# A change to a kernel

A Trainium2 kernel in raw Bass. Each change is traced through the code before it is run; then its result is given, and at the end why.

## The inputs

The reference program's inputs, by name, type and shape:

~~~text
x: float32 [2, 2048, 512]
ctx_1024: float32 [2, 128, 512]
L0_xattn_Wq: float32 [512, 512]
L0_xattn_bq: float32 [512]
L0_xattn_Wk: float32 [512, 512]
L0_xattn_bk: float32 [512]
L0_xattn_Wv: float32 [512, 512]
L0_xattn_bv: float32 [512]
L0_xattn_Wo: float32 [512, 512]
L0_xattn_bo: float32 [512]
L0_ffn_router_w: float32 [16, 512]
L0_ffn_correction_bias: float32 [16]
L0_ffn_gate_w: float32 [16, 512, 128]
L0_ffn_up_w: float32 [16, 512, 128]
L0_ffn_down_w: float32 [16, 128, 512]
L0_ffn_shared_gate_w: float32 [1024, 512]
L0_ffn_shared_up_w: float32 [1024, 512]
L0_ffn_shared_down_w: float32 [512, 1024]
~~~

## The kernel

This version passes the check below. Parts that the changes do not touch are left out, as marked.

~~~python
from contextlib import ExitStack
import numpy as np
import concourse.bass as bass
from concourse import mybir
F32 = mybir.dt.float32
F16 = mybir.dt.float16
ALU = mybir.AluOpType
ACT = mybir.ActivationFunctionType
AX_X = mybir.AxisListType.X
P = 128
B, L, D = 2, 2048, 512
M = 128
TOP_K = int(2 * np.log(L))
E, H = 16, 128
# ... lines 15 to 17 left out
KC = D // P
S = B * L
T = S // P
TB = 4
NB = S // (P * TB)
BLK = P * TB
NA = L // P
PTW = M + L + M
EARLY = L - BLK
STEPS = (((0, L // 2), (L // 2, EARLY)), ((0, EARLY),))
# ... lines 28 to 37 left out
HALF = NB // B
# ... lines 39 to 48 left out
LAST = range(FIRST * SH, S // BLK * SH)
OLD = (6, 7, 7)
OUT_AT, IN_AT, QUARTER_AT = (10, 16, 22, 28), (36, 42, 48, 54), (60, 68, 76, 84)
OLD_IN = {-1: (0, 1), 0: (2, 3), 1: (4, 5), 2: (6, 7), 7: (8, 9), 9: (10, 11), 11: (12, 13), 12: (14, 15), 16: (16, 17), 18: (18, 19)}
X1_IN = {4: (24, 25), 5: (26, 27), 13: (28, 29), 14: (30, 31)}
# ... lines 54 to 59 stand in the diff
ROUND = 12582912.0
GONE = -3.0e38
C_ID, C_ONES, C_J0, C_J1, C_IS, C_T = 0, 128, 132, 260, 388, 516
C_END = C_T + NA * P
R_EXP, R_BLK, R_TRI = 0, E, E + COLUMNS
R_END = R_TRI + P
def constants():
# ... lines 67 to 69 left out
    c[:, C_ONES:C_ONES + 4] = [1, 1, 1, -1]
# ... lines 71 to 78 left out
    for a in range(NA):
# ... lines 80 to 96 left out
def build(nc, x, ctxT, wk, wqT, wv, wo, biases, bo, cb, routerT, gu_w, dn_w, const, const_r, out):
    with ExitStack() as ctx:
        def sem(name):
            return ctx.enter_context(nc.semaphore(name))
        KB = 1024
# ... lines 102 to 113 left out
        wk_sb, wq_sb = view(0, [KC, D]), view(8 * KB, [KC, D])
        wv_sb, wo_sb = view(16 * KB, [KC, D]), view(24 * KB, [KC, D])
        ctx_sb = view(32 * KB, [KC, B * M])
        kT, vT = view(36 * KB, [KC, B * M]), view(40 * KB, [KC, B * M])
# ... lines 118 to 123 left out
        skew_c = [view(o + 80 * KB, [L]), view(o + 88 * KB, [L])]
        skew_d = [view(o + 88 * KB, [L]), view(24 * KB, [L])]
# ... lines 126 to 129 left out
        vo = view(o1 + 10368, [B, D])
# ... lines 131 to 138 left out
        pt = [view(o2, [PTW]), view(o1, [PTW])]
        c_sb, c_t = view(o2 + 9216, [C_T]), view(o2 + 16 * KB, [NA * P])
# ... lines 141 to 187 left out
        bias_sb = little(3 * KC)
        bqk = little(B)
# ... lines 190 to 199 left out
        var8, std8, rstd8, nmr8 = ([by_block[:, (2 + i) * NB + q, :] for q in range(NB)] for i in range(4))
# ... lines 201 to 203 left out
        mirrored = little(2 * (NA + 1)).rearrange("p (v a) -> p v a", v=2)
        even_s = little(NA)
        even_w = little(2 * NA)
# ... lines 207 to 210 left out
        ones_row, spare, inv_b = row_of.bitcast(F32), little(1), little(B)
# ... lines 212 to 221 left out
        bank = [ctx.enter_context(nc.psum_tensor(f"bank{i}", [P, 512], F32)) for i in range(8)]
        bank16 = [bk[:, :].bitcast(F16) for bk in bank]
        pt_dram = nc.dram_tensor("pt_dram", [B, P, PTW], F32)
        g_dram = nc.dram_tensor("g_dram", [B, M + L], F32)
# ... lines 226 to 246 left out
        def skewed(b, start, pitch, first, end):
            return bass.AP(pt_dram, b * P * PTW + start + first, [[pitch, P], [1, end - first]])
        s_const, s_tables, s_kw2 = sem("identity_in"), sem("tables_in"), sem("wk_in_2")
        s_kw, s_qw, s_vw, s_ow = (sem(n) for n in ("wk_in", "wq_in", "wv_in", "wo_in"))
        s_x = [sem(f"x_in{q}") for q in range(NB)]
        s_misc = sem("router_in")
        s_mm, s_mm_sb = sem("projection_done"), sem("projection_saved")
        s_var, s_std, s_xn = sem("var_ready"), sem("std_ready"), sem("xn_ready")
        s_nmr, s_xna = sem("shift_ready"), sem("xn_ready_by_act")
        s_tp, s_tp_sb = sem("transposed"), sem("transposes_saved")
        s_pt, s_pt_sb = sem("pt_done"), sem("pt_saved")
        s_ptw = [sem(f"pt_written{b}") for b in range(B)]
        s_sk, s_sk2 = ([sem(f"skew_{part}_in{b}") for b in range(B)] for part in ("early", "late"))
        s_u, s_u_sb = sem("sums_done"), sem("sums_saved")
        s_ev, s_ev_sb = sem("even_done"), sem("even_saved")
        s_mT, s_mT_sb = sem("mean_done"), sem("mean_saved")
        s_cand, s_cand_in = sem("candidates_ready"), sem("candidates_in")
        s_best, s_exp = sem("best_ready"), sem("exp_done")
        s_list, s_list_in, s_tile_exp = sem("chosen_ready_by_tile"), sem("chosen_in_by_tile"), sem("tile_exp_done")
        s_total, s_inv = sem("total_spread"), sem("total_inverted")
        s_g, s_gw = sem("g_ready"), sem("g_written")
        s_xbo, s_warm = sem("x_plus_bo"), sem("zeros_ready")
        s_st = [sem("circulant_in0"), sem("circulant_in1")]
        s_at, s_x1, s_bn = sem("attention_done"), sem("x1_ready"), sem("bn_stats_done")
# ... lines 271 to 310 left out
        for k, olds in enumerate(OLD):
            turns += [(FIRST + k, (FIRST + k) * TB + t) for t in range(TB)]
            turns += [(FIRST + k, m) for m in range(sum(OLD[:k]), sum(OLD[:k + 1]))]
        of_block = [[n for n, (k, m) in enumerate(turns) if k == FIRST + b] for b in range(len(OLD))]
# ... lines 315 to 328 left out
        def _(sp):
            def x_in(q):
                sp.dma_start(x_sb[:, TB * q:TB * q + TB, :], x_rows[q]).then_inc(s_x[q], 16)
            sp.dma_start(bias_sb, biases).then_inc(s_kw, 16)
            sp.dma_start(ctx_sb, ctxT).then_inc(s_kw, 16)
            sp.dma_start(wk_sb[:, 0:KC // 2, :], wk[:, 0:KC // 2, :]).then_inc(s_kw, 16)
            sp.dma_start(wk_sb[:, KC // 2:KC, :], wk[:, KC // 2:KC, :]).then_inc(s_kw2, 16)
            x_in(0)
            sp.dma_start(wq_sb, wqT).then_inc(s_qw, 16)
            sp.dma_start(c_sb[:, 0:C_J0], const[:, 0:C_J0]).then_inc(s_const, 16)
            for q in range(1, HALF):
                x_in(q)
            sp.dma_start(c_sb[:, C_J0:C_T], const[:, C_J0:C_T]).then_inc(s_tables, 16)
            sp.dma_start(c_t, const[:, C_T:C_END]).then_inc(s_tables, 16)
            x_in(HALF)
            sp.dma_start(bo_sb, bo).then_inc(s_misc, 16)
            sp.dma_start(rt32, routerT).then_inc(s_misc, 16)
# ... lines 346 to 362 stand in the diff
                sp.dma_start(pt_dram[b][:, 0:M], pt[b][:, 0:M]).then_inc(s_ptw[b], 16)
                sp.wait_ge(s_ptw[b], 16 * (len(STEPS[b]) + 2))
                sp.dma_start(skew_c[b][:, EARLY - M:L], skewed(b, 2 * M - 1, PTW - 1, EARLY - M, L)).then_inc(s_sk2[b], 16)
                sp.dma_start(skew_d[b][:, EARLY:L], skewed(b, 1, PTW + 1, EARLY, L)).then_inc(s_sk2[b], 16)
                sp.dma_start(skew_d[b][:, 0:M], skewed(b, 1, PTW + 1, 0, M)).then_inc(s_sk2[b], 16)
            def candidates_in(b):
                sp.wait_ge(s_cand, b + 1)
                sp.dma_start(row_c[b][0:1, :].rearrange("o (a n) -> o a n", n=CW), cand[0:NA, :]).then_inc(s_cand_in, 16)
            def chosen_in(b):
                sp.wait_ge(s_list, b + 1)
                sp.dma_start(chosen_l[0:NA, :], row_l[b][0:1, :].rearrange("o (a n) -> o a n", n=CW + 1)
                             ).then_inc(s_list_in, 16)
            def delays(b):
                sp.wait_ge(s_g, b + 1)
                sp.dma_start(g_dram[b, M:M + L].rearrange("(a p) -> a p", p=P), weights[0:NA, :]).then_inc(s_gw, 16)
                sp.dma_start(g_dram[b:b + 1, 0:M], weights[NA - 1:NA, :]).then_inc(s_gw, 16)
                sp.wait_ge(s_gw, 32 * (b + 1))
            def circulant(k, j):
                sp.dma_start(st[j], bass.AP(g_dram, (k // (NB // B)) * (M + L) + k % (NB // B) * BLK + 1, [[1, P], [1, BLK]])
                             ).then_inc(s_st[j], 16)
            def x1_out(k):
                sp.wait_ge(s_x1, TB * (k + 1))
                sp.dma_start(x1_rows[k], x_sb[:, k * TB:k * TB + TB, :]).then_inc(s_x1w, 16)
            def second_norm_out(k, j):
                sp.wait_ge(*((s_hi, k) if k else (s_hi0, TB)))
                sp.dma_start(xr_rows[k][:, :, 0:D], hi16[j]).then_inc(s_xrw[j], 16)
                sp.wait_ge(*((s_lo, k) if k else (s_lo0, TB)))
                sp.dma_start(xr_rows[k][:, :, D:2 * D], lo16[j]).then_inc(s_xrw[j], 16)
            def next_circulant(k):
                sp.wait_ge(s_at, TB * (k - 1))
                circulant(k, k % 2)
            def turned(k, dst):
                sp.wait_ge(s_xrw[k % 2], 32 * (k // 2 + 1))
                return sp.dma_start_transpose(dst, xr_dram[k * BLK:(k + 1) * BLK, :])
# ... lines 397 to 399 left out
            def turned_in(k, dst):
                sp.wait_ge(s_xt, 16 * k)
                turned(k, dst).then_inc(s_xt, 16)
# ... lines 403 to 410 left out
                sp.dma_start(stage_r[j][:, 0:2 * D], item3(gu_w, SH + n)).then_inc(s_stage_r[j], 16)
                sp.dma_start(stage_r[j][:, 2 * D:3 * D], item3(dn_w, SH + n)).then_inc(s_stage_r[j], 16)
# ... lines 413 to 437 stand in the diff
            x1_out(2)
            chosen_in(1)
            delays(1)
            next_circulant(4)
            second_norm_out(2, 0)
            for_router(2)
            x1_out(3)
            next_circulant(5)
            sp.wait_ge(s_x1w, 16 * 4)
            x1_in(0)
            for n in range(3, NB):
                second_norm_out(n, n % 2)
# ... lines 450 to 454 left out
                if n + 3 < NB:
                    next_circulant(n + 3)
# ... lines 457 to 538 left out
            for n, (k, m) in enumerate(turns):
# ... lines 540 to 548 left out
        def _(pe):
            mm, turn = nc.tensor.matmul, nc.tensor.transpose
            def project(dst, lhs, rhs):
                for k in range(KC):
                    last = mm(dst, lhs(k), rhs(k), start=(k == 0), stop=(k == KC - 1))
                last.then_inc(s_mm, 1)
            def turn_first(q):
                for p, t in enumerate(ORDER):
                    pe.wait_ge(*((s_xn, 2 * q + t + 1) if t < 2 else (s_xna, 2 * q + t - 1)))
                    if q:
                        pe.wait_ge(s_tp_sb, (q - 1) * TB + p + 1)
                    if q == 4:
                        pe.wait_ge(s_mm_sb, 14)
# ... lines 562 to 567 stand in the diff
                    pe.wait_ge(s_pt_sb, q - 1)
                b = q // HALF
                for k in range(KC):
                    last = mm(bank[4 + q % 2][:, :], g_sb[:, k, b * M:b * M + M], xnT[q % 2][:, k, :],
                              start=(k == 0), stop=(k == KC - 1))
# ... lines 573 to 604 stand in the diff
                mm(e, c_sb[:, C_ID:C_ID + P], sums, start=True, stop=False)
                mm(e, c_sb[:, C_J0:C_J0 + P], mirrored[:, :, 0:NA], start=False, stop=False)
                mm(e, c_sb[:, C_J1:C_J1 + P], mirrored[:, :, 1:NA + 1], start=False, stop=True).then_inc(s_ev, 1)
            def mean_correlation(b):
                pe.wait_ge(s_ev_sb, 3 * (b + 1))
                m = bank[7][0:NA, 64:64 + P]
                mm(m, even_s, c_sb[:, C_IS:C_IS + P], start=True, stop=False)
                for a in range(NA):
                    last = mm(m, even_w[:, NA - a:2 * NA - a], c_t[:, a * P:a * P + P],
                              start=False, stop=(a == NA - 1))
                last.then_inc(s_mT, 1)
            def spread_total(b, dst):
                pe.wait_ge(s_exp, b + 1)
                mm(dst, ones_row[0:1, :], total[0:1, :], start=True, stop=True).then_inc(s_total, 1)
            def attention(n, t, b):
                mm(bank[b][:, :], st[n % 2][:, t * P:t * P + P], vo[:, n // HALF, :], start=True, stop=True
                   ).then_inc(s_at, 1)
            pe.wait_ge(s_warm, 1)
            for i in range(WARM):
                mm(bank[6][:, :], zeros[:, 0:P], zeros, start=True, stop=True)
            pe.wait_ge(s_kw, 48)
            for k in range(KC):
                if k == KC // 2:
                    pe.wait_ge(s_kw2, 16)
                for c in range(KC):
                    last = mm(bank[c][:, 0:M], wk_sb[:, k, c * P:c * P + P], column(ctx_sb, k, 0),
                              start=(k == 0), stop=(k == KC - 1))
                    if k == KC - 1:
                        last.then_inc(s_mm, 1)
            pe.wait_ge(s_mm_sb, 4)
            for k in range(KC):
                last = mm(bank[7][:, 2 * M:2 * M + 1], column(kT, k, 0), bias_sb[:, k:k + 1],
                          start=(k == 0), stop=(k == KC - 1))
            last.then_inc(s_mm, 1)
            pe.wait_ge(s_qw, 16)
            for c in range(KC):
                if c == 3:
                    pe.wait_ge(s_mm_sb, 5)
                project(bank[4 + c][:, 0:M], lambda k: wq_sb[:, k, c * P:c * P + P], lambda k: column(kT, k, 0))
            pe.wait_ge(s_const, 16)
            turn_first(0)
            pe.wait_ge(s_mm_sb, 9)
            second_k(0)
            second_k(1)
            turn_first(1)
            correlate(0)
            turn_first(2)
            correlate(1)
# ... lines 653 to 662 stand in the diff
            last.then_inc(s_mm, 1)
# ... lines 664 to 713 stand in the diff
                    for m, (xv, wp, c) in enumerate((xv, wp, c) for xv, wp in PARTS for c in range(KC)):
                        last = mm(bank[7][:, 256 + t * E:256 + t * E + E], rows[:, xv * KC + c, t * P:t * P + P],
                                  (rt_hi, rt_lo)[wp][:, c, :], start=(m == 0), stop=(m == 3 * KC - 1))
                last.then_inc(s_lg, 1)
            def shared_half(g, half):
                k, c = g // SH, g % SH
# ... lines 720 to 727 stand in the diff
                pe.wait_ge(s_shl, g + 1)
                if c == 0:
                    pe.wait_ge(s_x1s, g // SH * TB)
                for t in range(TB):
                    for n, (hv, wp) in enumerate(PARTS):
                        last = mm(bank[2 + t][:, :], s_hb[:, g % 2, hv, t * P:t * P + P], (dn_hi_s, dn_lo_s)[wp][:, c, :],
                                  start=(c == 0 and n == 0), stop=(c == SH - 1 and n == 2))
                last.then_inc(s_sd, 1)
            def places():
                pe.wait_ge(s_chosen, 1)
                mm(bank[6][:, :], tri16, chosen, start=True, stop=False)
                for t in range(T - 1, 1, -1):
                    mm(bank[6][:, t * E:T * E], ones16, chosen[:, 0:(T - t) * E], start=False, stop=False,
                       skip_group_check=True)
                mm(bank[6][:, :], ones16, chosen_after[:, 0:T * E], start=False, stop=True)
                for t in range(T):
                    last = mm(bank[7][:, 0:E], ones16, chosen[:, t * E:t * E + E], start=(t == 0), stop=(t == T - 1))
                last.then_inc(s_rank, 1)
            def tokens(tiles):
                for t in range(*tiles):
                    pe.wait_ge(s_hot, t + 1)
                    for i in range(TOP_E):
                        last = mm(bank[6][:, 0:COLUMNS], hot_row[t % 4][:, i, :], hot_blk[t % 4][:, i, :],
                                  start=(t == i == 0), stop=(t == T - 1 and i == TOP_E - 1))
                    last.then_inc(s_hot_used, 1)
            def next_attention(n, t):
                if t == 0:
                    pe.wait_ge(s_st[n % 2], 16 * (n // 2 + 1))
                pe.wait_ge(s_x1, n * TB + t)
                attention(n, t, 6)
            for g in range(FIRST * SH):
# ... lines 759 to 777 left out
                    places()
                if g:
# ... lines 780 to 789 stand in the diff
                if g:
                    shared_down(g - 1)
# ... lines 792 to 795 left out
                if g == 4:
                    pe.wait_ge(s_lgs, 2)
                    spread_total(1, bank[7][:, 200:201])
                if g in ROUTE:
# ... lines 800 to 803 left out
                    if n == 2:
                        pe.wait_ge(s_inv, 2)
# ... lines 806 to 823 left out
            def gate_up(s, e):
# ... lines 825 to 835 left out
                for n, (xv, wp, kc) in enumerate((xv, wp, kc) for xv, wp in PARTS for kc in range(KC)):
                    last = mm(bank[2 + j][:, 0:2 * H], rows[:, xv * KC + kc, :],
# ... lines 838 to 914 left out
        def _(act):
            A = nc.scalar.activation
            def save_pt(q):
                b, n = q // HALF, q % HALF
                act.wait_ge(s_pt, q + 1)
                src, bias = bank[4 + q % 2], bqk[:, b:b + 1]
                if n == 0:
                    A(pt[b][:, M + L:PTW], src[:, 0:M], ACT.Identity, bias=bias)
                if n == 3:
                    A(pt[b][:, 0:M], src[:, BLK - M:BLK], ACT.Identity, bias=bias)
                A(pt[b][:, M + n * BLK:M + (n + 1) * BLK], src[:, :], ACT.Identity, bias=bias).then_inc(s_pt_sb, 1)
            def first_std(q):
                act.wait_ge(s_var, q + 1)
                A(std8[q], var8[q], ACT.Sqrt).then_inc(s_std, 1)
            def normalise(q):
                act.wait_ge(s_nmr, q + 1)
                for t in (2, 3):
                    if q:
                        act.wait_ge(s_tp, (q - 1) * TB + TURN_AT[t] + 1)
                    A(xn[:, t, :], x_sb[:, q * TB + t, :], ACT.Identity, bias=nmr8[q][:, t:t + 1],
                      scale=rstd8[q][:, t:t + 1]).then_inc(s_xna, 1)
            def save_turned(q):
                if q >= 2:
                    act.wait_ge(s_pt, q - 1)
                for p, t in enumerate(ORDER):
                    act.wait_ge(s_tp, q * TB + p + 1)
                    A(xnT[q % 2][:, :, t * P:t * P + P], bank[t][:, :].rearrange("p (k n) -> p k n", k=KC), ACT.Copy
                      ).then_inc(s_tp_sb, 1)
            def save_columns(dst, c, b, src, bias):
                if bias is None:
                    op = A(dst[:, c, b * M:b * M + M], src, ACT.Copy)
                else:
                    op = A(dst[:, c, b * M:b * M + M], src, ACT.Identity, bias=bias_sb[:, bias * KC + c:bias * KC + c + 1])
                op.then_inc(s_mm_sb, 1)
            act.wait_ge(s_warm, 1)
            A(spare, zeros[:, 0:1], ACT.Sqrt)
            for c in range(KC):
                act.wait_ge(s_mm, c + 1)
                save_columns(kT, c, 0, bank[c][:, 0:M], 1)
            act.wait_ge(s_mm, 5)
            A(bqk[:, 0:1], bank[7][:, 2 * M:2 * M + 1], ACT.Copy).then_inc(s_mm_sb, 1)
            first_std(0)
            normalise(0)
            for c in range(KC):
                act.wait_ge(s_mm, 5 + c + 1)
                save_columns(g_sb, c, 0, bank[4 + c][:, 0:M], None)
            for q in range(1, HALF):
                first_std(q)
                save_turned(q - 1)
                normalise(q)
                if q >= 2:
                    save_pt(q - 2)
            save_turned(3)
            save_pt(2)
            first_std(4)
            normalise(4)
            save_pt(3)
            act.wait_ge(s_mm, 13)
# ... lines 973 to 987 stand in the diff
                    act.wait_ge(s_total, b)
                A(top_e[0:1, :], best[0:1, :], ACT.Exp, bias=negmax[0:1, :], accum_out=total[0:1, :]).then_inc(s_exp, 1)
            def tile_exp(b):
                act.wait_ge(s_list_in, 16 * (b + 1))
                if b:
                    act.wait_ge(s_gw, 32 * b)
                act.wait_ge(s_mT_sb, b + 1)
# ... lines 995 to 1009 stand in the diff
            def second_hi(k, j):
                act.wait_ge(s_xn2, TB * k)
                if k >= 2:
                    act.wait_ge(s_xrw[j], 32 * (k // 2))
                A(hi16[j], xn, ACT.Copy).then_inc(s_hi, 1)
            def save_logits(k):
                act.wait_ge(s_lg, k + 1)
                dst = early if k < 2 else scores
                A(dst[:, k * TB * E:k * TB * E + TB * E], bank[7][:, 256:256 + TB * E], ACT.Copy).then_inc(s_lgs, 1)
            def shared_weights_hi(n):
                j = stage_of(n)
                act.wait_ge(s_stage[j], 32 * (n // 2 % 2 + 1))
                if n == 0:
                    act.wait_ge(s_mm, 28)
                    act.wait_ge(s_lo0, TB)
                if n == 4:
                    act.wait_ge(s_u, 2)
# ... lines 1027 to 1035 stand in the diff
            act.wait_ge(s_sk[0], 64)
            act.wait_ge(s_sk2[0], 48)
# ... lines 1038 to 1052 stand in the diff
            def silu(g):
                act.wait_ge(s_sg, g + 1)
                act.wait_ge(s_sh32, g)
                A(s_silu, bank[0][:, :], ACT.Silu, scale=1.0 / WS).then_inc(s_ss, 1)
            def h_hi(g):
# ... lines 1058 to 1060 left out
                A(s_hb[:, g % 2, 0, :], s_h, ACT.Copy).then_inc(s_shh, 1)
            def routed_weights_hi(n):
                w = stage_r[n % 2]
                act.wait_ge(s_stage_r[n % 2], 32 * (n // 2 + 1))
                A(gu_hi_r[:, n, :], w[:, 0:2 * D], ACT.Copy, scale=WS)
                A(dn_hi_r[:, n, :], w[:, 2 * D:3 * D], ACT.Copy, scale=WS).then_inc(s_wrd_r, 1)
                act.wait_ge(s_wrd_r, n + 1)
                A(w, w, ACT.Copy, scale=WS).then_inc(s_whi_r, 1)
            converted = 0
            for g in range(FIRST * SH):
                if g - 1 in ROUTE:
                    save_logits(ROUTE[g - 1])
                if g == 3:
                    tile_exp(1)
                if g in NORM and g:
                    second_hi(NORM[g], NORM[g] % 2)
                if g == 0:
                    act.wait_ge(s_ptw[1], 48)
                silu(g)
                if g == 0:
                    second_hi(1, 1)
                if g - 1 in ATTEND:
                    second_std(ATTEND[g - 1])
                h_hi(g)
                if g == 2 * SH:
                    for src in (early, scores[:, 2 * TB * E:]):
                        at_col = 0 if src is early else 2 * TB * E
                        act.wait_ge(s_lgs, NB)
                        A(scores[:, at_col:at_col + src.shape[1]], src, ACT.Sigmoid, scale=1.0 / WS).then_inc(s_sig, 1)
# ... lines 1090 to 1101 left out
            def silu_hi(s, n):
# ... lines 1103 to 1106 left out
                A(r_silu[:, j, :], bank[2 + j][:, 0:P], ACT.Silu, scale=1.0 / WS).then_inc(s_rs, 1)
# ... lines 1108 to 1110 left out
                A(r_hb[:, j, 0, :], r_h[:, j, :], ACT.Copy).then_inc(s_rhh, 1)
            def save_y(s, n, before):
# ... lines 1113 to 1115 left out
                A(y_sb[n % 4], bank[6 + n % 2][:, :], ACT.Copy, scale=1.0 / WS).then_inc(s_ye, 1)
# ... lines 1117 to 1131 left out
            for n in LAST:
                act.wait_ge(s_sg, n + 1)
                act.wait_ge(s_sh32, n)
                A(s_silu, bank[GATE_UP[n % 2][0]][:, :], ACT.Silu, scale=1.0 / WS).then_inc(s_ss, 1)
                h_hi(n)
        @block.vector
        def _(dve):
            link = Links(dve, s_dve)
            V = nc.vector
            def save_sums(b):
                dve.wait_ge(s_u, b + 1)
                u = bank[4 if b else 6][:, 0:2 * NA].rearrange("p (a v) -> p v a", v=2)
                V.tensor_copy(sums, u).then_inc(s_u_sb, 1)
                V.tensor_copy(mirrored[:, :, 0:1], u[:, :, 0:1]).then_inc(s_u_sb, 1)
                V.tensor_copy(mirrored[:, :, 1:NA + 1], u[:, :, ::-1]).then_inc(s_u_sb, 1)
            def save_even(b):
                dve.wait_ge(s_ev, b + 1)
                V.tensor_copy(even_s, bank[7][:, 0:NA]).then_inc(s_ev_sb, 1)
                V.tensor_copy(even_w[:, 0:NA], bank[7][:, NA:2 * NA]).then_inc(s_ev_sb, 1)
                V.tensor_copy(even_w[:, NA:2 * NA], bank[7][:, NA:2 * NA]).then_inc(s_ev_sb, 1)
            def save_mean(b):
# ... lines 1153 to 1155 left out
                V.tensor_copy(meanT[0:NA, :], bank[7][0:NA, 64:64 + P]).then_inc(s_mT_sb, 1)
            def best_of_tiles(b):
                m, k = meanT[0:NA, :], masked[0:NA, :]
# ... lines 1159 to 1161 left out
                link.done(V.max(cand[0:NA, 0:8], m))
                link.done(V.match_replace(k, cand[0:NA, 0:8], m, GONE))
                V.max(cand[0:NA, 8:16], k).then_inc(s_cand, 1)
            def best_of_all(b):
# ... lines 1166 to 1177 left out
                link.start(V.tensor_scalar(l3[:, :, CW:CW + 1], best[0:1, 0:1].unsqueeze(1).broadcast_to([1, NA, 1]),
# ... lines 1179 to 1183 left out
            def tile_weights(b):
                m, k, w = meanT[0:NA, :], masked[0:NA, :], weights[0:NA, :]
                dve.wait_ge(s_list_in, 16 * (b + 1))
                link.done(V.match_replace(k, chosen_l[0:NA, 0:8], m, GONE))
                link.done(V.match_replace(k, chosen_l[0:NA, 8:16], k, GONE))
                dve.wait_ge(s_tile_exp, b + 1)
# ... lines 1190 to 1200 stand in the diff
                link.wait()
                V.tensor_scalar(var8[q], mv8[q][:, :, 1], EPS, None, ALU.add).then_inc(s_var, 1)
            def normalise(q):
                m, r = mv8[q], rstd8[q]
                dve.wait_ge(s_std, q + 1)
                link.done(V.reciprocal(r, std8[q]))
                V.scalar_tensor_tensor(nmr8[q], m[:, :, 0], -1.0, r, ALU.mult, ALU.mult).then_inc(s_nmr, 1)
                for t in (0, 1):
                    if q:
                        dve.wait_ge(s_tp, (q - 1) * TB + TURN_AT[t] + 1)
                    V.tensor_scalar(xn[:, t, :], x_sb[:, q * TB + t, :], m[:, t, 0:1], r[:, t:t + 1],
                                    ALU.subtract, ALU.mult).then_inc(s_xn, 1)
            V.memset(zeros, 0.0).then_inc(s_warm, 1)
            for q in range(HALF):
                moments(q)
                normalise(q)
            for q in (4, 5):
                moments(q)
            normalise(4)
# ... lines 1220 to 1224 left out
            V.tensor_copy(id16, c_sb[:, C_ID:C_ID + P]).then_inc(s_rt, 1)
            V.tensor_copy(tri16, cr_sb[:, R_TRI:R_TRI + P])
            V.memset(chosen_after[:, 0:E], 0.0)
            V.tensor_copy(places16, cr_sb[:, R_BLK:R_BLK + COLUMNS])
            V.memset(ones_row[0:1, :], 1.0)
# ... lines 1230 to 1244 stand in the diff
                dve.wait_ge(s_at, m + 1)
                dve.wait_ge(s_xbo, m + 1)
                V.scalar_tensor_tensor(xr, bank[b][:, :], inv_b[:, n // HALF:n // HALF + 1], xr, ALU.mult, ALU.add
                                       ).then_inc(s_x1, 1)
                settled(dve)
                dve.wait_ge(s_x1, m + 1)
                V.bn_stats(stats[:, t, :], xr).then_inc(s_bn, 1)
# ... lines 1252 to 1258 left out
            def second_normalise(n):
                dst, s_done = (xn, s_xn2) if n else (xn_b0, s_xn0)
                dve.wait_ge(s_std2, n + 1)
                V.reciprocal(rstd, std).then_inc(s_rstd, 1)
                dve.wait_ge(s_rstd, n + 1)
                if n == 0:
                    dve.wait_ge(s_mm, 18)
# ... lines 1266 to 1270 left out
                for t in range(TB):
                    V.tensor_scalar(dst[:, t, :], x_sb[:, n * TB + t, :], mv[:, t, 0:1], rstd[:, t:t + 1],
# ... lines 1273 to 1288 left out
            def shared_weights_lo(n):
# ... lines 1290 to 1293 left out
                V.scalar_tensor_tensor(gu_lo_s[:, n, :], stage_gu[j], WS, gu_hi_s[:, n, :], ALU.mult, ALU.subtract)
                V.scalar_tensor_tensor(dn_lo_s[:, n, :], stage_dn[j], WS, dn_hi_s[:, n, :], ALU.mult, ALU.subtract
# ... lines 1296 to 1315 stand in the diff
            shared_weights_lo(2)
            def chunk(g):
# ... lines 1318 to 1321 left out
                if g == 5:
                    invert_total(1)
                    dve.wait_ge(s_inv, 2)
                if g == 3:
                    tile_weights(1)
                if g in ATTEND:
                    x1_tile(ATTEND[g], 0, 6)
                    x1_tile(ATTEND[g], 1, 6)
                if g - 1 in ATTEND:
                    x1_tile(ATTEND[g - 1], 2, 6)
# ... lines 1332 to 1334 left out
                    x1_tile(ATTEND[g - 1], 3, 6)
# ... lines 1336 to 1347 left out
            def tiles(v, n=E):
# ... lines 1349 to 1354 left out
            link.done(V.tensor_tensor(tiles(biased), tiles(scores), cb_sb.unsqueeze(1).broadcast_to([P, T, E]), ALU.add))
# ... lines 1356 to 1419 left out
            src, dst = first_a, first_b
            for d in (1, 2, 4, 8):
                link.start(V.tensor_copy(dst[:, 0:d], src[:, 0:d]))
                link.done(V.tensor_tensor(dst[:, d:E], src[:, d:E], src[:, 0:E - d], ALU.add))
                src, dst = dst, src
# ... lines 1425 to 1550 left out
        def _(pool):
            pool.iota(token_int, pattern=[[P, T]], base=0, channel_multiplier=1).then_inc(s_ids, 1)
            pool.wait_ge(s_misc, 64)
            def add_bo(q):
                pool.wait_ge(s_xn, 2 * (q + 1))
                pool.wait_ge(s_xna, 2 * (q + 1))
                for t in range(TB):
                    xq = x_sb[:, q * TB + t, :]
                    pool.tensor_tensor(xq, xq, bo_sb, ALU.add).then_inc(s_xbo, 1)
# ... lines 1560 to 1569 left out
            for q in range(4):
                add_bo(q)
            pool.wait_ge(s_mm, 18)
            pool.wait_ge(s_st[0], 16)
            for n in range(2):
# ... lines 1575 to 1585 stand in the diff
            for n in range(4, 6):
                shared_weights_in(n)
# ... lines 1588 to 1607 left out
            def gather(s, r, at, dst, done, following):
# ... lines 1609 to 1611 left out
                pool.indirect_dma_start(
                    out=dst, out_offset=None, in_=xr_dram[:, :],
# ... lines 1614 to 1616 left out
            def gather_known(at):
                s = order[at]
                if s % 4 == 3:
                    dst, done = xd[s // 4 % 2], s_xd[s // 4 % 2]
# ... lines 1621 to 1624 left out
                else:
                    dst, done = xg[:, s % 4, :], s_xg[s % 4]
                    if s >= 4:
                        pool.wait_ge(s_tx, on_tensor(s) - 2)
                gather(s, at % 8, at, dst, done, order[at + 1] if at + 1 < BLOCKS else None)
# ... lines 1630 to 1632 left out
            with pool.Fori(1, LOOPED + 1) as i:
                for r, n in enumerate(IN_EIGHT):
                    if n % 4 == 3:
                        dst, done = xd[n // 4], s_xd[n // 4]
                        pool.wait_ge(s_dt[n // 4], 16 * i)
                    else:
                        dst, done = xg[:, n % 4, :], s_xg[n % 4]
# ... lines 1640 to 1694 left out
~~~

## The check

Each version is built for the chip and then run in the instruction-level simulator with its race detector on. The run must end, and the outputs must be finite and agree with the reference within bounds. A version can fail by a data race, a semaphore race, a deadlock, NaN or inf, wrong values, a read of memory that it has not written, or a refusal by the build. The simulator fills memory that was never written with NaN and refuses most reads of bytes that still belong to an earlier tile. The race detector takes semaphore waits and drains, with what follows from them, as order. Queue order serves between TensorE's matmuls and transposes, except in the row-tile case below; on another engine it does not order a compute instruction's write after an earlier compute instruction's read, whatever the distance. It also counts as data races, when nothing orders them, two engines on one PSUM bank and 32-partition quadrant, reads included; two matmuls from different row tiles of one tiling mode into one bank and quadrant; and two Pool instructions in which different Q7 cores both read or both write the same 16 partitions, the cores being counted from each operand's start partition. A wait on an engine's compute instruction covers its earlier compute instructions. Most reads of SBUF or PSUM bytes last written under another tensor's name are refused, padding included.

## Change 1, to the kernel above

~~~diff
--- before.py
+++ after.py
@@ -54,6 +54,8 @@
 TURN_IN = (3, 6, 8, 10)
 TURNS_AT = (0, 1, 1, 2, *(1, 2) * 8, 1, 1, 1, 1)
 RING = 4
+SUM_AT = {**{(0, 0, 2 * i + 3): i for i in range(1, 5)}, **{(0, 1, 2 * i - 9): i for i in range(5, 11)},
+          (1, 0, 1): 0, **{(1, 0, 2 * i - 19): i for i in range(11, NA)}}
 WEIGHTS = {0: (3, 4), 1: (5,), 4: (6,), 5: (7,)}
 WARM = 6
 ID_MID = S / 2.0
@@ -346,17 +348,14 @@
             sp.dma_start(cb_sb, cb).then_inc(s_misc, 16)
             sp.dma_start(cr_sb, const_r).then_inc(s_misc, 16)
             x_in(HALF + 1)
-            def skew_early(b):
-                for n, (lo, hi) in enumerate(STEPS[b]):
-                    sp.wait_ge(s_pt_sb, 4 * b + hi // BLK)
-                    sp.dma_start(pt_dram[b][:, M + lo:M + hi], pt[b][:, M + lo:M + hi]).then_inc(s_ptw[b], 16)
-                    sp.wait_ge(s_ptw[b], 16 * (n + 1))
-                    if b:
-                        sp.wait_ge(s_u, b)
-                        sp.wait_ge(s_mm, 28)
-                    sp.dma_start(skew_c[b][:, max(lo - M, 0):hi - M], skewed(b, 2 * M - 1, PTW - 1, max(lo - M, 0), hi - M)
-                                 ).then_inc(s_sk[b], 16)
-                    sp.dma_start(skew_d[b][:, max(lo, M):hi], skewed(b, 1, PTW + 1, max(lo, M), hi)).then_inc(s_sk[b], 16)
+            def skew_early(n):
+                lo, hi = STEPS[0][n]
+                sp.wait_ge(s_pt_sb, hi // BLK)
+                sp.dma_start(pt_dram[0][:, M + lo:M + hi], pt[0][:, M + lo:M + hi]).then_inc(s_ptw[0], 16)
+                sp.wait_ge(s_ptw[0], 16 * (n + 1))
+                sp.dma_start(skew_c[0][:, max(lo - M, 0):hi - M], skewed(0, 2 * M - 1, PTW - 1, max(lo - M, 0), hi - M)
+                             ).then_inc(s_sk[0], 16)
+                sp.dma_start(skew_d[0][:, max(lo, M):hi], skewed(0, 1, PTW + 1, max(lo, M), hi)).then_inc(s_sk[0], 16)
             def skew_late(b):
                 sp.wait_ge(s_pt_sb, 4 * (b + 1))
                 sp.dma_start(pt_dram[b][:, M + EARLY:PTW], pt[b][:, M + EARLY:PTW]).then_inc(s_ptw[b], 16)
@@ -413,25 +412,27 @@
             def item3(d, i):
                 return d[bass.ds(i, 1)].rearrange("a p n -> (a p) n")
             skew_early(0)
+            skew_early(1)
             skew_late(0)
             sp.dma_start(wv_sb, wv).then_inc(s_vw, 16)
+            x_in(6)
             sp.dma_start(wo_sb, wo).then_inc(s_ow, 16)
-            for q in (6, 7):
-                x_in(q)
+            x_in(7)
             candidates_in(0)
             chosen_in(0)
             delays(0)
             for k in range(2):
                 circulant(k, k)
             second_norm_out(0, 0)
+            sp.wait_ge(s_pt_sb, 7)
+            sp.dma_start(pt_dram[1][:, M:M + EARLY], pt[1][:, M:M + EARLY]).then_inc(s_ptw[1], 16)
             turned_in(0, xtb_c[:, 0, :, :])
             next_circulant(2)
+            skew_late(1)
+            next_circulant(3)
+            second_norm_out(1, 1)
             x1_out(0)
-            skew_early(1)
-            next_circulant(3)
-            skew_late(1)
             x1_out(1)
-            second_norm_out(1, 1)
             sp.wait_ge(s_u, B)
             turned_in(1, xtb_c[:, 1, :, :])
             candidates_in(1)
@@ -562,6 +563,8 @@
                     for k in range(KC):
                         last = turn(bank[t][:, k * P:k * P + P], xn[:, t, k * P:k * P + P], c_sb[:, C_ID:C_ID + P])
                     last.then_inc(s_tp, 1)
+                    if q == HALF:
+                        skewed_sum(0, STEPS[0][1][0] // P - 1 + p)
             def correlate(q):
                 pe.wait_ge(s_tp_sb, q * TB + TB)
                 if q >= 2:
@@ -573,32 +576,26 @@
                 last.then_inc(s_pt, 1)
             def column(v, k, b):
                 return v[:, k, b * M:b * M + M]
-            def skewed_sums(b, dst, tiles):
-                for a in tiles:
-                    mm(dst[:, 2 * a:2 * a + 2], skew_c[b][:, a * P:a * P + P], c_sb[:, C_ONES:C_ONES + 2],
-                       start=True, stop=False)
-                    last = mm(dst[:, 2 * a:2 * a + 2], skew_d[b][:, a * P:a * P + P],
-                              c_sb[:, C_ONES + 2:C_ONES + 4], start=False, stop=True)
-                return last
+            SUMS = (bank[6][:, 0:2 * NA], bank[4][:, 0:2 * NA])
+            def skewed_sum(b, a):
+                dst = SUMS[b][:, 2 * a:2 * a + 2]
+                mm(dst, skew_c[b][:, a * P:a * P + P], c_sb[:, C_ONES:C_ONES + 2], start=True, stop=False)
+                return mm(dst, skew_d[b][:, a * P:a * P + P], c_sb[:, C_ONES + 2:C_ONES + 4], start=False, stop=True)
+            def project_and_sum(dst, lhs, rhs, tiles):
+                for k in range(KC):
+                    last = mm(dst, lhs(k), rhs(k), start=(k == 0), stop=(k == KC - 1))
+                    if k < len(tiles):
+                        summed = skewed_sum(0, tiles[k])
+                last.then_inc(s_mm, 1)
+                return summed
             def second_k(c):
                 project(bank[7][:, c * M:c * M + M], lambda k: wk_sb[:, k, c * P:c * P + P], lambda k: column(ctx_sb, k, 1))
             def second_g(c):
                 project(bank[4][:, c * M:c * M + M], lambda k: wq_sb[:, k, c * P:c * P + P], lambda k: column(kT, k, 1))
-            def value(b, dst):
-                for c in range(KC):
-                    project(dst[:, c * M:c * M + M], lambda k: wv_sb[:, k, c * P:c * P + P], lambda k: column(ctx_sb, k, b))
+            def value_part(b, dst, c):
+                project(dst[:, c * M:c * M + M], lambda k: wv_sb[:, k, c * P:c * P + P], lambda k: column(ctx_sb, k, b))
             def value_out(b, dst):
                 project(dst[:, :], lambda k: column(vT, k, b), lambda k: wo_sb[:, k, :])
-            SUMS = (bank[6][:, 0:2 * NA], bank[4][:, 0:2 * NA])
-            def sums_early(b, n):
-                lo, hi = STEPS[b][n]
-                pe.wait_ge(s_sk[b], 32 * (n + 1))
-                if b:
-                    pe.wait_ge(s_pt_sb, 7)
-                skewed_sums(b, SUMS[b], range(max(lo // P - 1, 1), hi // P - 1))
-            def sums_late(b):
-                pe.wait_ge(s_sk2[b], 48)
-                skewed_sums(b, SUMS[b], [0, *range(EARLY // P - 1, NA)]).then_inc(s_u, 1)
             def even_parts(b):
                 pe.wait_ge(s_u_sb, 3 * (b + 1))
                 e = bank[7][:, 0:2 * NA].rearrange("p (v a) -> p v a", v=2)
@@ -653,10 +650,12 @@
             turn_first(3)
             correlate(2)
             correlate(3)
-            sums_early(0, 0)
-            second_k(2)
-            second_k(3)
-            sums_early(0, 1)
+            pe.wait_ge(s_sk[0], 32)
+            for c in (2, 3):
+                project_and_sum(bank[7][:, c * M:c * M + M], lambda k: wk_sb[:, k, c * P:c * P + P],
+                                lambda k: column(ctx_sb, k, 1), range(3 * c - 5, 3 * c - 2))
+            pe.wait_ge(s_sk[0], 64)
+            turn_first(4)
             pe.wait_ge(s_mm_sb, 13)
             for k in range(KC):
                 last = mm(bank[0][:, 0:1], column(kT, k, 1), bias_sb[:, k:k + 1], start=(k == 0), stop=(k == KC - 1))
@@ -664,50 +663,57 @@
             pe.wait_ge(s_pt_sb, 3)
             second_g(0)
             second_g(1)
-            sums_late(0)
-            second_g(2)
+            pe.wait_ge(s_sk2[0], 48)
+            for c, tiles in ((2, (0, 11, 12)), (3, (13, 14, 15))):
+                summed = project_and_sum(bank[4][:, c * M:c * M + M], lambda k: wq_sb[:, k, c * P:c * P + P],
+                                         lambda k: column(kT, k, 1), tiles)
+            summed.then_inc(s_u, 1)
+            pe.wait_ge(s_vw, 16)
+            pe.wait_ge(s_pt_sb, 4)
+            value_part(0, bank[5], 0)
             pe.wait_ge(s_tables, 32)
             even_parts(0)
-            second_g(3)
+            value_part(0, bank[5], 1)
             mean_correlation(0)
-            turn_first(4)
-            pe.wait_ge(s_vw, 16)
-            value(0, bank[6])
+            value_part(0, bank[5], 2)
+            value_part(0, bank[5], 3)
             pe.wait_ge(s_mm_sb, 18)
             correlate(4)
+            turn_first(5)
             pe.wait_ge(s_ow, 16)
             pe.wait_ge(s_mm_sb, 22)
             pe.wait_ge(s_mT_sb, 1)
             value_out(0, bank[7])
-            pe.wait_ge(s_pt_sb, 4)
-            spread_total(0, bank[5][:, 0:1])
+            spread_total(0, bank[6][:, 0:1])
+            correlate(5)
             pe.wait_ge(s_mm_sb, 23)
             pe.wait_ge(s_st[0], 16)
-            for t, b in enumerate((6, 7, 5, 4)):
-                if b == 5:
-                    pe.wait_ge(s_inv, 1)
+            for t, b in enumerate((7, 4, 6, 5)):
                 if b == 4:
                     pe.wait_ge(s_pt_sb, 5)
+                if b == 6:
+                    pe.wait_ge(s_inv, 1)
+                if b == 5:
+                    pe.wait_ge(s_pt_sb, 6)
                 attention(0, t, b)
-            turn_first(5)
-            pe.wait_ge(s_x1, 1)
-            value(1, bank[6])
+            turn_first(6)
             pe.wait_ge(s_x1, 3)
-            correlate(5)
+            for c in range(KC):
+                value_part(1, bank[6], c)
+            pe.wait_ge(s_st[1], 16)
+            attention(1, 0, 7)
+            pe.wait_ge(s_x1, 4)
             pe.wait_ge(s_mm_sb, 27)
-            value_out(1, bank[7])
-            turn_first(6)
-            pe.wait_ge(s_mm_sb, 28)
-            pe.wait_ge(s_st[1], 16)
-            for t in (0, 1):
-                attention(1, t, 6 + t)
-            pe.wait_ge(s_x1, 4)
+            value_out(1, bank[5])
             correlate(6)
             turn_first(7)
-            for t in (2, 3):
-                pe.wait_ge(s_x1, TB + t - 1)
-                attention(1, t, 4 + t)
+            pe.wait_ge(s_x1, TB + 1)
+            attention(1, 1, 7)
+            pe.wait_ge(s_mm_sb, 28)
             correlate(7)
+            attention(1, 2, 6)
+            pe.wait_ge(s_x1, TB + 2)
+            attention(1, 3, 7)
             pe.wait_ge(s_rt, 3)
             def logits(n, rows):
                 for t in range(TB):
@@ -720,8 +726,17 @@
                 xt = (xtb_c if k < WITH else xtb_p)[:, k % 2, :, :]
                 for n, (xv, wp, kc) in enumerate((xv, wp, kc) for xv, wp in PARTS for kc in range(KC)):
                     at = kc * 2 * H + half * H
+                    if g == half == 0 and n == 4:
+                        pe.wait_ge(s_sk[1], 32)
+                        pe.wait_ge(s_pt_sb, 7)
+                    if g == 1 and half == n == 0:
+                        pe.wait_ge(s_sk2[1], 48)
                     last = mm(bank[half][:, :], (gu_hi_s, gu_lo_s)[wp][:, c, at:at + H], xt[:, xv * KC + kc, :],
                               start=(n == 0), stop=(n == 3 * KC - 1))
+                    if (g, half, n) in SUM_AT:
+                        summed = skewed_sum(1, SUM_AT[g, half, n])
+                        if SUM_AT[g, half, n] == NA - 1:
+                            summed.then_inc(s_u, 1)
                 last.then_inc((s_sg, s_su)[half], 1)
             def shared_down(g):
                 c = g % SH
@@ -780,10 +795,8 @@
                     pe.wait_ge(s_sh32, g)
                 shared_half(g, 1)
                 if g == 0:
-                    sums_early(1, 0)
                     pe.wait_ge(s_x1, 2 * TB)
                     logits(0, xtb_c[:, 0, :, :])
-                    sums_late(1)
                 if g == 1:
                     pe.wait_ge(s_lgs, 1)
                     even_parts(1)
@@ -973,15 +986,16 @@
             for c in range(KC):
                 save_columns(kT, c, 1, bank[7][:, c * M:c * M + M], 1)
             first_std(5)
-            act.wait_ge(s_std, 6)
-            A(spare, std8[5][:, 0:1], ACT.Exp)
+            save_turned(4)
             act.wait_ge(s_mm, 14)
             A(bqk[:, 1:2], bank[0][:, 0:1], ACT.Copy).then_inc(s_mm_sb, 1)
+            normalise(5)
             act.wait_ge(s_mm, 18)
             for c in range(KC):
                 save_columns(g_sb, c, 1, bank[4][:, c * M:c * M + M], None)
-            save_turned(4)
-            normalise(5)
+            first_std(6)
+            act.wait_ge(s_std, 7)
+            A(spare, std8[6][:, 0:1], ACT.Exp)
             def best_exp(b):
                 act.wait_ge(s_best, b + 1)
                 if b:
@@ -995,15 +1009,17 @@
                 A(weights[0:NA, :], meanT[0:NA, :], ACT.Exp, bias=chosen_l[0:NA, CW:CW + 1]).then_inc(s_tile_exp, 1)
             act.wait_ge(s_mm, 22)
             for c in range(KC):
-                save_columns(vT, c, 0, bank[6][:, c * M:c * M + M], 2)
+                save_columns(vT, c, 0, bank[5][:, c * M:c * M + M], 2)
             best_exp(0)
             save_pt(4)
+            save_turned(5)
             tile_exp(0)
             act.wait_ge(s_mm, 23)
             A(vo[:, 0, :], bank[7][:, :], ACT.Copy).then_inc(s_mm_sb, 1)
+            normalise(6)
+            save_pt(5)
             A(spare, std8[0][:, 0:1], ACT.Sqrt)
-            for q in (6, 7):
-                first_std(q)
+            first_std(7)
             def second_std(k):
                 act.wait_ge(s_var2, k + 1)
                 A(std, var_eps, ACT.Sqrt).then_inc(s_std2, 1)
@@ -1027,9 +1043,9 @@
                     act.wait_ge(s_wlo, 4)
                 A(gu_hi_s[:, n, :], stage_gu[j], ACT.Copy, scale=WS)
                 A(dn_hi_s[:, n, :], stage_dn[j], ACT.Copy, scale=WS).then_inc(s_whi, 1)
-            save_turned(5)
+            save_turned(6)
             second_std(0)
-            normalise(6)
+            normalise(7)
             act.wait_ge(s_mm, 27)
             for c in range(KC):
                 save_columns(vT, c, 1, bank[6][:, c * M:c * M + M], 2)
@@ -1038,15 +1054,12 @@
             for t in range(TB):
                 act.wait_ge(s_xn0, t + 1)
                 A(hi16[0][:, t, :], xn_b0[:, t, :], ACT.Copy).then_inc(s_hi0, 1)
-            save_pt(5)
             act.wait_ge(s_mm, 28)
-            A(vo[:, 1, :], bank[7][:, :], ACT.Copy).then_inc(s_mm_sb, 1)
-            save_turned(6)
+            A(vo[:, 1, :], bank[5][:, :], ACT.Copy).then_inc(s_mm_sb, 1)
             shared_weights_hi(0)
-            normalise(7)
             save_pt(6)
+            save_turned(7)
             shared_weights_hi(1)
-            save_turned(7)
             save_pt(7)
             second_std(1)
             shared_weights_hi(2)
@@ -1190,11 +1203,13 @@
                 V.scalar_tensor_tensor(w, k, GONE, w, ALU.is_le, ALU.mult).then_inc(s_g, 1)
             def invert_total(b):
                 dve.wait_ge(s_total, b + 1)
-                V.reciprocal(inv_b[:, b:b + 1], bank[5][:, 0:1] if b == 0 else bank[7][:, 200:201]).then_inc(s_inv, 1)
-            def moments(q):
+                V.reciprocal(inv_b[:, b:b + 1], bank[6][:, 0:1] if b == 0 else bank[7][:, 200:201]).then_inc(s_inv, 1)
+            def stats_of(q, tiles):
                 dve.wait_ge(s_x[q], 16)
-                for t in range(TB):
+                for t in tiles:
                     link.start(V.bn_stats(stats[:, t, :], x_sb[:, q * TB + t, :]))
+            def moments(q, tiles=range(TB)):
+                stats_of(q, tiles)
                 link.wait()
                 for t in range(TB):
                     link.start(V.bn_aggr(mv8[q][:, t, :], stats[:, t, :]))
@@ -1230,15 +1245,17 @@
             dve.wait_ge(s_ids, 1)
             V.tensor_scalar(token_id, token_int, -ID_MID, None, ALU.add)
             V.memset(ones16, 1.0).then_inc(s_rt, 1)
+            normalise(5)
             save_sums(0)
             save_even(0)
+            moments(6)
             save_mean(0)
             best_of_tiles(0)
-            normalise(5)
+            stats_of(7, (0, 1))
             best_of_all(0)
+            moments(7, (2, 3))
             tile_weights(0)
-            for q in (6, 7):
-                moments(q)
+            normalise(6)
             def x1_tile(n, t, b):
                 m = n * TB + t
                 xr = x_sb[:, m, :]
@@ -1296,20 +1313,18 @@
                                        ).then_inc(s_wlo, 1)
             invert_total(0)
             dve.wait_ge(s_inv, 1)
-            for t, b in enumerate((6, 7, 5, 4)):
+            for t, b in enumerate((7, 4, 6, 5)):
                 x1_tile(0, t, b)
             x1_moments(0)
-            normalise(6)
+            normalise(7)
             second_normalise(0)
             for t in range(TB):
                 dve.wait_ge(s_hi0, t + 1)
                 V.tensor_tensor(lo16[0][:, t, :], xn_b0[:, t, :], hi16[0][:, t, :], ALU.subtract).then_inc(s_lo0, 1)
-            normalise(7)
-            for t in (0, 1):
-                x1_tile(1, t, 6 + t)
+            x1_tile(1, 0, 7)
             shared_weights_lo(0)
-            for t in (2, 3):
-                x1_tile(1, t, 4 + t)
+            for t, b in ((1, 7), (2, 6), (3, 7)):
+                x1_tile(1, t, b)
             x1_moments(1)
             shared_weights_lo(1)
             second_normalise(1)
@@ -1575,11 +1590,16 @@
                 shared_weights_in(n)
             add_bo(4)
             pool.wait_ge(s_lo0, TB)
-            for q in (5, 6):
-                add_bo(q)
+            add_bo(5)
+            pool.wait_ge(s_ptw[1], 16)
+            pool.wait_ge(s_u, 1)
+            pool.wait_ge(s_mm, 28)
+            pool.dma_start(skew_c[1][:, 0:EARLY - M], skewed(1, 2 * M - 1, PTW - 1, 0, EARLY - M)).then_inc(s_sk[1], 16)
+            pool.dma_start(skew_d[1][:, M:EARLY], skewed(1, 1, PTW + 1, M, EARLY)).then_inc(s_sk[1], 16)
             pool.wait_ge(s_wlo, 1)
             shared_weights_in(2)
-            add_bo(7)
+            for q in (6, 7):
+                add_bo(q)
             pool.wait_ge(s_wlo, 2)
             shared_weights_in(3)
             pool.wait_ge(s_pt, NB)
~~~

### Trace

1. Hunks in order.
 - `SUM_AT` maps (g, half, n) to a sum tile of batch 1.
 - SP: `skew_early` serves batch 0 only. Batch 1's early `pt` write goes after `second_norm_out(0, 0)`, and `skew_late(1)` moves before `next_circulant(3)`.
 - PE: batch-0 sums are spread through `turn_first(4)`, `second_k` and `second_g`. `value(0)` uses bank 5, `value_out(1)` bank 5, block-0 attention banks 7, 4, 6, 5, block-1 attention banks 7, 7, 6, 7.
 - PE: batch-1 sums are interleaved in `shared_half`.
 - ACT: turns, normalises and `save_pt` reordered.
 - DVE: `moments` split by `stats_of`, `normalise` calls reordered.
 - Pool: issues both early skew loads of batch 1 on `s_sk[1]`.

2. Does `SUM_AT` cover every tile? (0,0,2i+3), i=1..4, gives n=5,7,9,11. (0,1,2i-9), i=5..10, gives n=1,3,...,11. (1,0,1) gives tile 0. (1,0,2i-19), i=11..15, gives n=3,...,11. All n lie below 3*KC=12, so tiles 0..15 occur once each. Tile 15 is last, at (1,0,11), and raises `s_u`. For batch 0: `turn_first(4)` gives STEPS[0][1][0]//P-1+p = 1024//128-1+p = 7..10; `project_and_sum` c=2 gives range(1,4), c=3 gives range(4,7); the late calls give 0,11,12 and 13,14,15. That is all sixteen.

3. Are the loads there? The first step loads `skew_c` columns 0..896 and `skew_d` 128..1024, so tiles 1..6 are in both; `s_sk[0]` 32 suffices because STEPS[0][1] loads wait on `s_ptw[0]` 32. That wait follows the first two loads' issue. The passing code has the same pair of waits, but closure needs a line: both second loads wait for `s_pt_sb` 3 and a DRAM write, with no wait on `s_sk[0]`. The detector accepted the same increments against the same `s_sk[0]` 32 wait in the passing version. PT 3 is raised from `save_pt(2)`, which follows `correlate(2)`, before the wait in both versions, so nothing new arises.

4. Do the interleaved groups spoil accumulation? Sums go to bank 6; `second_k` accumulates in bank 7, `second_g` in bank 4, `turn_first` in banks 0..3. Different banks keep `first_mm` clears apart. For batch 1, sums go to bank 4 while halves accumulate in banks 0 and 1. Each sum pair closes before the next starts. At g=0 and g=1, banks 2..5 belong to `shared_down`: it writes bank[2+t], including bank 4 at t=2. `shared_down(g-1)` at g=1 runs after `shared_half(1, ...)`, as its diff position follows `shared_half(g, 1)`. It would write bank 4 after the sums; its reader `save_sums(1)` must come before. The passing code ended sums at g=0 and had `even_parts(1)` at g=1 before `shared_down(0)`. `even_parts` waits `s_u_sb` 6, which covers all reads of bank 4.

5. Does `even_parts(1)` still follow the new sums? It stands after `shared_half(g, 1)` at g==1, and tile 15 is in half 0 of g=1. `s_u` reaches 2 before it. DVE's `save_sums(1)` waits `s_u` 2; its position in `chunk` is in left-out lines. If it precedes what PE's half 0 of g=1 needs, a cycle would need PE half 0 of g=1 to wait on a later DVE product. Half 0 of g=1 waits for the `s_ss` count of g=0, produced by ACT's `silu(0)`; the printed lines do not show `save_sums(1)` in DVE `chunk(0)`. SP's `sp.wait_ge(s_u, B)` precedes `turned_in(1, ...)`; block 1's tokens are first needed later than g=1.

6. SP order cycle? `skew_late(1)` waits `s_pt_sb` 8, which needs ACT `save_pt(7)`. Behind it stand `next_circulant(3)`, `second_norm_out(1, 1)` and `x1_out(0)`. `save_pt(7)` needs `correlate(7)`, after `attention(1, 1, 7)`, which needs `s_st[1]` 16 from circulant 1, issued earlier. ACT's `shared_weights_hi(0)` waits `s_stage`, from Pool. `turned_in(0)` precedes with `s_xrw` only. `second_norm_out(0, 0)` waits `s_hi0`, `s_lo0` of 4. No cycle through these.

7. The SP wait `s_pt_sb` 7 before the early `pt` write is ahead of `turned_in(0)`. It depends on `save_pt(6)`, after `shared_weights_hi(0)`, which waits `s_mm` 28 and `s_lo0`. `s_mm` 28 is `value_out(1)`, needing `s_mm_sb` 27 and `s_x1` 4. Count of `s_mm`: 4+1+4+2=11, `project_and_sum` two makes 13, one bias makes 14, `second_g` 18, value 22, out 23, value 27, out 28. The waits agree.

8. Does Pool cycle? It waits `s_lo0` 4, `add_bo(5)` on `s_xn` 12 and `s_xna` 12, then `s_ptw[1]` 16, needing `s_pt_sb` 7, which needs `shared_weights_hi(0)` on `s_stage[0]` 32. Items 0 and 1 are issued earlier by `for n in range(2)`. `save_pt(6)` precedes `shared_weights_hi(1)`. PE reaching `correlate(7)` needs `s_x1` 5, and x1 tile 4 needs `s_xbo` 5 from `add_bo(4)`... `s_xbo` m+1 with m=4 is `add_bo(1)`. Good. `s_x1` 6 needs DVE `shared_weights_lo(0)`, which needs `s_whi` 1 from ACT. `shared_weights_hi(0)` needs nothing from that. Block 1's `attention(1, 3, 7)` waits 6. No loop.

9. `s_ptw[1]`: Pool waits 16, from the early write. `skew_late(1)` writes [M+EARLY:PTW] and [0:M], then waits 16*(len(STEPS[1])+2)=48. Could the late writes meet Pool's wait of 16? The late writes are issued after SP's `sp.wait_ge(s_pt_sb, 8)`, without any SP wait on `s_ptw[1]` 16. Between them SP runs `turned_in(0)` and `next_circulant(2)`, which wait on `s_xrw`, `s_xt` and `s_at`. In the removed code, `sp.wait_ge(s_ptw[b], 16 * (n + 1))` stood between the early and the late writes. Does Pool's passage precede the late issue? `s_pt_sb` 8 comes from ACT `save_pt(7)`, after `shared_weights_hi(1)`, which waits `s_stage[1]` for item 1, issued by Pool before the wait. Pool's wait for 16 is thus not an ancestor of `save_pt(7)`.

10. Is any other path ordering it? `correlate(7)` needs `s_tp_sb` of q=7 from `save_turned(7)`, then `normalise(7)`; DVE's `normalise(7)` precedes `x1_tile(1, ...)`, whose `s_xbo` 5..8 is met by `add_bo(1)`. None depends on Pool's `add_bo(6)` or skew loads. `turned_in(0)`'s transpose is not waited by SP before `skew_late(1)`; `s_xt` 0 only. `next_circulant(2)` waits `s_at` 4, long met. So increments of the two late writes can, with the early write partly landed, meet the wait of 16: each DMA posts its +1s per engine, and the Trainium skill on DMA states that two DMAs in flight sharing one semaphore let such a threshold pass before the first has landed.

11. How would the detector name it? The wait for 16 on `s_ptw[1]` can be met by the early or the late write's increments; all three go through SP without an intermediate wait. That is a semaphore race, and following it the read of `pt_dram[1]` by Pool loses its order. In `skew_late(1)` itself two writes share the semaphore, but the only wait after them is for the full 48, which is unambiguous. The same shape for batch 0: SP waits 16, then 32, before later writes.

12. Remaining places. `s_sk[1]` has two Pool loads, waited at 32. `skew_c[1]` early reads on PE at n==4 also wait `s_pt_sb` 7, freeing bank 4 from `save_pt(6)`. DVE `stats_of(7, (0, 1))` overwrites `stats` tiles 0,1 after `moments(6)`; its `bn_aggr` reads come before `link.wait()` inside `moments` before `var8`, so they have finished. Bank 6 for `spread_total(0)` follows `s_mT_sb` 1, after `save_sums(0)`. Bank 5 for `value_part(0)` waits `s_pt_sb` 4.

13. Forecast: the wait `pool.wait_ge(s_ptw[1], 16)` against the unseparated late writes of `skew_late(1)` is the fault present on every schedule for a detector that goes by order; it should be reported as a semaphore race. The bank and count checks closed on printed lines; the deadlock question rests partly on left-out `chunk` lines and showed no cycle.

Verdict before the run: it fails with a semaphore race (chance of passing: 20 in 100).

### Result

The version deadlocked.

~~~text
DeadlockException: Deadlock detected!
simulate(): machine quiescent with 38 timeline(s) still parked — deadlock:
  core 0 I-1036: parked on SemWait { wait: SyncWait { sync_type: semaphore, id: 117, ant_name: Some("projection_saved"), wait_mode: sem_ge_imm, wait_value: Some(14), wait_reg: None }, receive_overhead_ns: 29 }
  core 0 I-18490: parked on SemWait { wait: SyncWait { sync_type: semaphore, id: 123, ant_name: Some("transposed"), wait_mode: sem_ge_imm, wait_value: Some(17), wait_reg: None }, receive_overhead_ns: 8 }
[cut]
~~~

## Trying a fix

The message is cut. "projection_saved" >= 14 is PE's `pe.wait_ge(s_mm_sb, 14)` in `turn_first(4)`; "transposed" >= 17 is ACT's first wait in `save_turned(4)`. Count 14 comes from saving `bqk[:, 1:2]`, which follows `save_turned(4)` on ACT and reads the bias product that PE now issues after `turn_first(4)`. Moving `turn_first(4)` ahead closed the cycle.

The old wait kept the turn from overwriting bank 0's product. The order is now reversed: the product must wait until ACT has read the turns, `s_tp_sb` 20; 13 does not cover that. `turn_first(5)` is covered by `s_mm_sb` 18. Replacing the guard keeps the early turn.

Step 9's `s_ptw[1]` hazard is also mended: SP waits for the early write before the late ones.

~~~diff
--- before.py
+++ after.py
@@ -429,4 +429,5 @@
             turned_in(0, xtb_c[:, 0, :, :])
             next_circulant(2)
+            sp.wait_ge(s_ptw[1], 16)
             skew_late(1)
             next_circulant(3)
@@ -559,6 +560,4 @@
                     if q:
                         pe.wait_ge(s_tp_sb, (q - 1) * TB + p + 1)
-                    if q == 4:
-                        pe.wait_ge(s_mm_sb, 14)
                     for k in range(KC):
                         last = turn(bank[t][:, k * P:k * P + P], xn[:, t, k * P:k * P + P], c_sb[:, C_ID:C_ID + P])
@@ -658,4 +657,5 @@
             turn_first(4)
             pe.wait_ge(s_mm_sb, 13)
+            pe.wait_ge(s_tp_sb, 5 * TB)
             for k in range(KC):
                 last = mm(bank[0][:, 0:1], column(kT, k, 1), bias_sb[:, k:k + 1], start=(k == 0), stop=(k == KC - 1))
~~~

`turn_first(4)` then needs only earlier normalises and saves, ACT reaches 20 on `s_tp_sb`, and the bias product follows in a free bank 0. `correlate(4)` waits 18 before `turn_first(5)` reuses that bank. SP's new wait needs only the early write already issued, so it adds no cycle and orders the late increments. The remaining risk is a hidden fault in the batch-1 sums or in left-out `chunk` lines, which the deadlock kept from running. Chance of passing: 73 in 100.

The patched version passed the check.

The run confirms that the hang is gone; the version was not run on a chip. The patch cures the cycle. The SP wait was not tested alone.

The bias product and `second_g` now wait until all four turns are saved, although the product needs only bank 0's.

"ACT's first wait in `save_turned(4)`" is wrong: `act.wait_ge(s_pt, q - 1)` comes first, and the parked wait may be DVE's in `normalise(5)`.

## Why change 1 failed

A wait can be met only if its increment does not depend on work that the same engine issues after the wait. In the original kernel the bias product preceded `turn_first(4)` on PE and ACT's copy preceded `save_turned(4)`, so the wait was met. The Trainium skill's page on debugging hangs lists an unsatisfiable set of semaphore waits as a cause, so a chip would hang too.

The trace in hindsight. Step 7 is where it went wrong: "The waits agree." Its `s_mm` total of 28 is right, but it never set the `s_mm_sb` waits against PE's new order. Step 2 visited `turn_first(4)` only for its sum tiles, and step 6 sought cycles only through SP. Step 4 rightly put `turn_first` in banks 0 to 3, apart from the sums, but did not note that the bias product still wrote `bank[0][:, 0:1]`, which is what the wait guarded.

The race of steps 9 to 11 on `s_ptw[1]` is supported by the printed lines: the late writes can meet Pool's wait of 16. No run showed it, since the deadlock comes first and the patched version puts SP's wait for 16 before the late writes. Step 11's "without an intermediate wait" holds only of waits on `s_ptw[1]`: by step 9, SP waits on other semaphores between the writes. Step 3 notes that SP does not wait for the first pair of loads on `s_sk[0]` before it issues the second. The check passed that shape in the kernel and in the patched version, where SP waits for 32 on `s_ptw[0]` between the two pairs. Step 13 forecast this race and said that the deadlock question "showed no cycle". That is false: the hang is certain on every schedule, and the lines that close its cycle are printed.

To carry over. When a change reorders calls on any engine, take each wait that has moved or whose producer has moved, including those under an `if` on an argument, and check that the increment it needs does not depend on work that the waiting engine issues after the wait.
